# A change to a kernel

A Trainium2 kernel in raw Bass. Each change is traced through the code before it is run; then its result is given, and at the end why.

## The inputs

From the reference program:

~~~python
kernel_name = 'mk_macaron_d1_jaxref_r4_709d52'
~~~

The reference program's inputs, by name, type and shape:

~~~text
L0_attn_hidden_states: float32 [1, 2048, 512]
L0_attn_Wq: float32 [512, 768]
L0_attn_Wk: float32 [512, 768]
L0_attn_Wv: float32 [512, 768]
L0_attn_Wa: float32 [512, 6]
L0_attn_Wb: float32 [512, 6]
L0_attn_Wg: float32 [512, 768]
L0_attn_Wo: float32 [768, 512]
L0_attn_conv_q: float32 [768, 4]
L0_attn_conv_k: float32 [768, 4]
L0_attn_conv_v: float32 [768, 4]
L0_attn_rms_w: float32 [128]
L0_ffn_gate_w: float32 [8, 512]
L0_ffn_gate_b: float32 [8]
L0_ffn_bias: float32 [8]
L0_ffn_w1: float32 [8, 352, 512]
L0_ffn_b1: float32 [8, 352]
L0_ffn_w2: float32 [8, 512, 352]
L0_ffn_b2: float32 [8, 512]
~~~

## The kernel

This version passes the check below. Parts that the changes do not touch are left out, as marked.

~~~python
from contextlib import ExitStack
import numpy as np
import concourse.bass as bass
from concourse import mybir
F32, F16, I32 = mybir.dt.float32, mybir.dt.float16, mybir.dt.int32
ACT = mybir.ActivationFunctionType
ALU = mybir.AluOpType
AX = mybir.AxisListType.X
P = 128
T, D = 2048, 512
E, HID = 8, 352
NT = T // P
KD = D // P
KH = 3
LAST = HID - 2 * P
SLOT_TILES = (2 * T + E * (P - 1)) // P
FW = KD * HID + KH * D
HEADS = 6
PAIRS = HEADS // 2
KINDS = 6
TAPS = 4
CH = 512
NCH = T // CH
TPC = CH // P
HALO = TAPS - 1
NCOL = PAIRS * KINDS * P
NAB = 2 * HEADS
BLOCK = 1024
PIECES = (KD * NCOL + 2 * PAIRS * D) // BLOCK
OWN = 4
PIECE = BLOCK + NAB
STAGES = 3
WSCALE = 256.0
UNSCALE = 1.0 / WSCALE
EPS = 1e-5
MAGIC = 12582912.0
# ... lines 37 to 43 stand in the diff
    def __call__(self, ins):
        self.n += 1
        ins.then_inc(self.sem, 1)
        return self.n
    def wait(self, token=None):
        self.eng.wait_ge(self.sem, self.base + (self.n if token is None else token))
    def loop(self, lo, hi, per, body):
        start, self.n = self.base + self.n, 0
        with self.eng.Fori(lo, hi) as i:
            self.base = start + (i - lo) * per
            body(i)
            assert self.n == per, (self.n, per)
        self.base, self.n = start + (hi - lo) * per, 0
def build(nc, x_in, ffn_w, gate_wT, gate_bias, b1, att_w, conv, rms_w, turns, out):
    ctx = ExitStack()
    with ctx:
        def sb(name, shape, dt=F32):
            return ctx.enter_context(nc.sbuf_tensor(name, shape, dt))
        def sem(name):
            return ctx.enter_context(nc.semaphore(name))
# ... lines 64 to 72 stand in the diff
        before = sb("before", [P, P])
        headmean = sb("headmean", [P, P])
        sel = sb("sel", [44, 2, PAIRS, P], F16)
        desc = sb("desc", [P, NT, E])
        lane = sb("lane", [P, P])
        tokid = sb("tokid", [P, NT])
        lane16 = sb("lane16", [P, P], F16)
        tokid16 = sb("tokid16", [P, NT], F16)
        power = sb("power", [P, TPC, 2])
        restart = sb("restart", [P, E, NT])
        half_pi = sb("half_pi", [P, 1])
        epsc = sb("epsc", [P, 1])
        conv_sb = sb("conv_sb", [P, PAIRS, 4, TAPS])
        cang = sb("cang", [P, PAIRS, 2, TAPS])
        rms_sb = sb("rms_sb", [P, 2])
# ... lines 88 to 96 stand in the diff
        nt4 = sb("nt4", [P, 4, TPC])
        rstd = sb("rstd", [P, NCH, 2, TPC])
        ATT = PIECES * PIECE
        ARENA = 38800
        space = sb("space", [P, ATT + ARENA])
        att = space[:, 0:ATT].bitcast(F16).rearrange("p (q s w) -> p q s w", q=PIECES, s=2)
        class Layout:
            def __init__(self, at=0):
                self.at = at
            def __call__(self, shape, dt=F32, rows=P):
                n = int(np.prod(shape))
                words = n if dt != F16 else (n + 1) // 2
                v = space[0:rows, ATT + self.at:ATT + self.at + words]
                self.at += words
                assert self.at <= ARENA, self.at
                if dt != F32:
                    v = v.bitcast(dt)
                if len(shape) > 1:
                    names = " ".join("abcd"[:len(shape)])
                    v = v.rearrange(f"p ({names}) -> p {names}", **dict(zip("abcd", shape)))
                return v
# ... lines 118 to 120 left out
        lay = Layout(E * FW)
        b1_bc = lay([E * HID])
        moe_at = lay.at
        xg = lay([2, D])
        xh, xl = lay([2, D], F16), lay([2, D], F16)
        z = lay([2, HID])
        hact = lay([2, KH * P])
        hh, hl = lay([2, KH, P], F16), lay([2, KH, P], F16)
        yo = lay([2, D])
        late_at = lay.at
        lay = Layout(moe_at)
        lg_first = lay([NCH, TPC, D])
        xnT_first = lay([2, KD, P])
        lay2 = Layout(STAGES * FW - ATT)
        late = Layout(late_at)
# ... lines 136 to 150 stand in the diff
        wstage = Layout(-ATT)([STAGES, FW])
        lay = Layout()
        raw = lay([PAIRS, 4, CH + HALO])
        xTh, xTl = lay([KD, CH], F16), lay([KD, CH], F16)
        abt, abs_ = lay([CH], rows=44), lay([CH], rows=44)
        sigab = lay([CH], F16, rows=44)
        carry = lay([PAIRS, 2])
        msq, root_ = lay([TPC, 2]), lay([TPC, 2])
        rootb = lay([TPC, 2, P // 2])
# ... lines 160 to 166 stand in the diff
        vcon = lay([2, CH])
        tmp = lay([4, CH])
        res = lay([PAIRS, 2, CH])
        sqs = lay([2, CH])
        sqa = lay([CH])
        on = lay([2, CH])
        oh, ol = lay([2 * PAIRS, CH], F16), lay([2 * PAIRS, CH], F16)
        ob = lay([2, D])
        x1t = lay([2, D])
        x2t = lay([2, D])
        lay = Layout(WEND)
# ... lines 178 to 185 stand in the diff
        def w2(ph, part, c, ev):
            return wflat[ph][:, bass.ds(ev * (2 * FW) + (part * FW + KD * HID + c * D), D)]
        def w_proj(part, k, col):
            at = k * NCOL + col
            return att[:, at // BLOCK, part, at % BLOCK:at % BLOCK + P]
        def w_ab(part, k):
            return att[:, k, part, BLOCK:PIECE]
        def w_out(part, r):
            at = KD * NCOL + r * D
            return att[:, at // BLOCK, part, at % BLOCK:at % BLOCK + D]
# ... lines 196 to 200 left out
        w_ready = sem("w_ready")
        w_save = sem("w_save")
        w_back = sem("w_back")
        a_in = sem("a_in")
        a_hi, a_lo = sem("a_hi"), sem("a_lo")
        g_in = [sem(f"g_in{i}") for i in range(NCH)]
        s_rstd = sem("s_rstd")
        s_xn = sem("s_xn")
        g_out = [sem(f"g_out{i}") for i in range(NCH)]
# ... lines 210 to 216 left out
        s_ohs = sem("s_ohs")
        s_inv = sem("s_inv")
        s_route = sem("s_route")
        xg_in = [sem("xg_in0"), sem("xg_in1")]
# ... lines 221 to 235 stand in the diff
        c_bc, c_scan, c_sq, c_sqa, c_ssq = (sem(n) for n in ("c_bc", "c_scan", "c_sq", "c_sqa", "c_ssq"))
        c_ms, c_pow, c_rb, c_root = (sem(n) for n in ("c_ms", "c_pow", "c_rb", "c_root"))
        c_norm, c_out, c_ob, c_x2 = (sem(n) for n in ("c_norm", "c_out", "c_ob", "c_x2"))
        dve_on = sem("dve_on")
# ... lines 240 to 246 stand in the diff
            return ap[bass.ds(g * CH, CH), :].rearrange("(a p) d -> p a d", p=P)
        @block.sync
        def _(sp):
            for dst, src in ((gw[:, :, :], gate_wT.rearrange("(k p) e -> p k e", p=P)),
                             (gb[:, :, :], gate_bias.partition_broadcast(P)),
# ... lines 252 to 317 stand in the diff
                for par in (0, 1):
                    sp.wait_ge(x2_st[par], 16 * (TPC // 2) * chunks + 1)
            def expert_back(e):
# ... lines 321 to 338 stand in the diff
                fetch_group(1, g)
            out_tiles(NCH - 2)
            for i in (0, 1):
                x1_in(NCH - 1, i)
# ... lines 343 to 351 left out
                x1_in(NCH - 1, i)
            sp.wait_ge(c_out, NT + 1)
            for e in (3, 4):
                expert_back(e)
# ... lines 356 to 375 stand in the diff
            def seq(ins):
                ch(ins)
                ch.wait()
            def select(out_, in_, op, fill, base, pattern, per_row):
                seq(gp.affine_select(out=out_, in_=in_, compare_op=op, fill=fill, base=base, pattern=pattern,
                                     channel_multiplier=per_row))
            def count(out_, base, pattern, per_row):
                return gp.iota(out_, pattern=pattern, base=base, channel_multiplier=per_row,
                               allow_small_or_imprecise_dtypes=True)
            for buf, value in ((ident, 0.0), (ones, 1.0), (headmean, 1.0 / P), (sel, 0.0),
                               (half_pi, PI2 / 4), (epsc, EPS), (restart, 1.0), (power, -0.5)):
                seq(gp.memset(buf.ap(), value))
            seq(gp.memset(restart[:, :, 0:1], 0.0))
            seq(gp.memset(headmean[0:64, 64:128], 0.0))
            seq(gp.memset(headmean[64:128, 0:64], 0.0))
# ... lines 391 to 397 left out
            count(tokid[:, :], 0, [[P, NT]], 1).then_inc(consts, 1)
            gp.wait_ge(consts, 1)
            gp.dma_start(b1_bc, b1.partition_broadcast(P)).then_inc(b1_in[0], 16)
            for e in range(E):
                if e < STAGES:
                    gp.wait_ge(g_in[e + 1], 16)
                else:
                    gp.wait_ge(w_ready, e - STAGES + 1)
# ... lines 406 to 425 stand in the diff
            def add_squares(u):
                gp.wait_ge(c_sq, u + 1)
                gp.wait_ge(c_ssq, u + 1)
                gp.tensor_tensor(sqa, sqs[:, 0], sqs[:, 1], ALU.add).then_inc(c_sqa, 1)
            def apply_gate(u, p):
                gp.wait_ge(c_on, u + 2)
                for eo in (0, 1):
                    last = gp.tensor_tensor(on[:, eo], on[:, eo], sg[:, p, eo], ALU.mult)
                last.then_inc(c_gated, 1)
            def add_out(c, keep=False):
                for i in range(TPC):
                    n, j = TPC * c + i, 2 * c + i // 2
                    gp.wait_ge(c_ob, n + 3)
                    gp.wait_ge(x1t_in[i % 2], 16 * (j + 1))
                    if keep:
                        dst = x2_tail[:, i]
                    else:
# ... lines 443 to 463 stand in the diff
                root_of(3 * c)
                if c:
                    add_out(c - 1)
                add_squares(3 * c + 1)
                apply_gate(3 * c, 0)
                root_of(3 * c + 1)
                add_squares(3 * c + 2)
# ... lines 471 to 480 stand in the diff
                for k in range(KD):
                    last = pe.transpose(dst[:, k * P:(k + 1) * P], src[:, k * P:(k + 1) * P], ident[:, :])
                return last
            def products(dst, terms):
                for n, (a, b) in enumerate(terms):
                    last = pe.matmul(dst, a, b, start=(n == 0), stop=(n == len(terms) - 1))
                return last
            def score_group(ph, g):
                o = NT * ph
                def xt(n):
                    pe.wait_ge(s_xn, o + n + 1)
                    pe.wait_ge(s_xtc, o + n + 1)
                    transpose4(bank[n % 2], lg[ph][:, n // TPC, n % TPC]).then_inc(s_xt, 1)
                def score(n):
                    pe.wait_ge(s_xtc, o + n + 3)
                    products(bank[2][:, n * E:(n + 1) * E],
                             [(xnT[ph][:, n % 2, k, :], gw[:, k, :]) for k in range(KD)]).then_inc(s_gate, 1)
# ... lines 498 to 502 left out
            def route(ph):
                pe.wait_ge(s_onehot, ph + 1)
                chosen = M8.rearrange("p a b -> p (a b)")
                products(bank[3][:, 0:NT * E], [(before[:, :], chosen)])
# ... lines 507 to 513 stand in the diff
                def xt(t, j, par):
                    pe.wait_ge(xg_in[par], 16 * (g - par * ph + j + 1))
                    pe.wait_ge(m_xl, o + t + 1)
                    transpose4(bank[par], xg[:, par]).then_inc(m_xt, 1)
                def up(t, par):
                    ev = pe.value_load(tile_exp[0:1, bass.ds(t, 1)], min_val=0, max_val=E - 1)
                    pe.wait_ge(m_xl, o + t + 3)
                    pe.wait_ge(m_zb, o + t + 1)
                    products(bank[2 + par][:, 0:HID],
                             [(a[:, par, k * P:(k + 1) * P], w1(ph, part, k, ev))
                              for k in range(KD) for a, part in ((xh, 0), (xh, 1), (xl, 0))]).then_inc(m_z, 1)
                    return ev
                def ht(t, par):
                    pe.wait_ge(m_h, o + t + 3)
                    pe.wait_ge(m_hl, o + t + 1)
                    for c in range(KH):
                        last = pe.transpose(bank[4 + par][:, c * P:(c + 1) * P], hact[:, par, c * P:(c + 1) * P], ident[:, :])
                    last.then_inc(m_ht, 1)
                def down(t, par):
                    ev = pe.value_load(tile_exp[0:1, bass.ds(t, 1)], min_val=0, max_val=E - 1)
                    pe.wait_ge(m_hl, o + t + 3)
                    pe.wait_ge(m_yo, o + t + 1)
# ... lines 536 to 538 left out
                pe.wait_ge(s_route, ph + 1)
                xt(0, 0, 0)
                if ph == 0:
                    pe.wait_ge(w_ready, E)
# ... lines 543 to 570 left out
            def logits(c):
                pe.wait_ge(c_xl, TPC * (c + 1))
                products(bank[6][0:NAB, :],
                         [(w_ab(part, k), x[:, k, :])
                          for k in range(KD) for part, x in ((0, xTh), (1, xTh), (0, xTl))]).then_inc(c_ab, 1)
            def project(c, p, between={}):
                for kind in range(KINDS):
# ... lines 578 to 582 left out
                    products(bank[kind % 3][:, :],
                             [(w_proj(part, k, col), x[:, k, :])
                              for k in range(KD) for part, x in ((0, xTh), (1, xTh), (0, xTl))]).then_inc(c_proj, 1)
            def spread(c, p):
# ... lines 587 to 589 left out
                products(bank[4][:, :], [(sel[:, 0, p, :], sigab)]).then_inc(c_bc, 1)
            def mean_square(u):
                pe.wait_ge(c_sqa, u + 2)
                for i in range(TPC):
                    last = products(bank[7][:, 2 * i:2 * i + 2], [(sqa[:, i * P:(i + 1) * P], heads)])
                last.then_inc(c_ssq, 1)
            def spread_roots(u):
                pe.wait_ge(c_rb, u + 1)
                pe.wait_ge(c_on, u + 1)
                for i in range(TPC):
                    last = products(bank[5][:, i * P:(i + 1) * P],
                                    [(rootb[:, i].rearrange("p h c -> p (h c)"), ident[:, :])])
                last.then_inc(c_root, 1)
# ... lines 603 to 612 left out
            def project_last(c):
                def part(i, units, start, stop):
                    terms = [(a[:, r, i * P:(i + 1) * P], w_out(w, r)) for r in units for a, w in ((oh, 0), (oh, 1), (ol, 0))]
                    for n, (a, b) in enumerate(terms):
                        last = pe.matmul(bank[LAST_BANKS[i]][:, :], a, b, start=start and n == 0, stop=stop and n == len(terms) - 1)
# ... lines 618 to 652 left out
            for s, n in ((s_gate, 2), (m_xt, 2), (m_z, 2), (m_ht, 2), (m_y, 2), (c_xt, 2), (c_ssq, 1), (c_out, 1), (c_root, 1)):
                pe.sem_inc(s, n)
# ... lines 655 to 660 left out
            pe.wait_ge(a_lo, PIECES + 1)
# ... lines 662 to 677 left out
        def _(act):
            ch = Chain(act, actc)
            def split_high(e):
                act.wait_ge(w_in[e % STAGES], 16 * (e // STAGES + 1))
                act.activation(wexp[:, e, 0:FW], wstage[:, e % STAGES], ACT.Copy, scale=WSCALE).then_inc(w_hi, 1)
# ... lines 683 to 696 left out
            def slots(ph):
                o = SLOT_TILES * ph
                def x_high(t, par):
                    act.wait_ge(m_xt, o + t + 3)
                    act.wait_ge(m_z, o + t + 1)
                    act.activation(xh[:, par], bank[par][:, :], ACT.Copy).then_inc(m_xh, 1)
                def silu(t, par):
                    act.wait_ge(m_zb, o + t + 3)
                    act.wait_ge(m_ht, o + t + 1)
                    act.activation(hact[:, par, 0:HID], z[:, par], ACT.Silu).then_inc(m_h, 1)
                def h_high(t, par):
                    act.wait_ge(m_ht, o + t + 3)
                    act.wait_ge(m_y, o + t + 1)
                    act.activation(hh[:, par].rearrange("p a b -> p (a b)"), bank[4 + par][:, 0:KH * P], ACT.Copy).then_inc(m_hh, 1)
                def piece(q):
                    act.wait_ge(a_in, 16 * (q + 1))
                    act.activation(att[:, bass.ds(q, 1), 0, :].rearrange("p a w -> p (a w)"), apiece, ACT.Copy, scale=WSCALE).then_inc(a_hi, 1)
                def step(t, par):
                    h_high(t, par)
                    silu(t + 1, 1 - par)
                    x_high(t + 2, par)
                x_high(0, 0)
                silu(0, 0)
                x_high(1, 1)
                split = 0 if ph else PIECES
                if split:
                    with act.Fori(0, split) as j:
                        step(2 * j, 0)
                        step(2 * j + 1, 1)
                        piece(j)
                with act.Fori(split, SLOT_TILES // 2 - 1) as j:
                    step(2 * j, 0)
                    step(2 * j + 1, 1)
                t = SLOT_TILES - 3
                step(t, 0)
                h_high(t + 1, 1)
                silu(t + 2, 0)
                h_high(t + 2, 0)
# ... lines 735 to 743 left out
            def logits_tanh(c):
                act.wait_ge(c_ab, c + 1)
                act.activation(abt[0:NAB], bank[6][0:NAB, :], ACT.Tanh, scale=0.5 * UNSCALE).then_inc(c_th, 1)
# ... lines 747 to 751 left out
            def evacuate(c, p, kinds):
                u = PAIRS * c + p
                for kind in kinds:
                    act.wait_ge(c_proj, KINDS * u + kind + 1)
                    if kind < 4:
                        act.wait_ge(c_conv, u + 1)
                        act.activation(raw[:, p, kind, HALO:], bank[kind % 3][:, :], ACT.Copy, scale=UNSCALE).then_inc(c_ev, 1)
                    else:
                        act.wait_ge(c_norm, u + 1)
                        act.activation(sg[:, p, kind - 4], bank[kind % 3][:, :], ACT.Silu, scale=UNSCALE).then_inc(c_ev, 1)
            def trig(u):
# ... lines 763 to 765 left out
                ch.wait()
# ... lines 767 to 771 left out
            def repeat_roots(u):
                act.wait_ge(c_pow, u + 1)
                act.wait_ge(c_root, u + 1)
                act.activation(rootb, root_.unsqueeze(3).to_broadcast([P, TPC, 2, P // 2]), ACT.Copy).then_inc(c_rb, 1)
            def gate_high(c, p):
                act.wait_ge(c_gated, PAIRS * c + p + 1)
                act.wait_ge(c_out, TPC * c + 1)
                for eo in (0, 1):
                    last = act.activation(oh[:, 2 * p + eo], on[:, eo], ACT.Copy)
                last.then_inc(c_oh, 1)
            def squares(u, p):
                act.wait_ge(c_scan, u + 2)
                act.wait_ge(c_sqa, u + 1)
                for eo in (0, 1):
                    last = act.activation(sqs[:, eo], res[:, p, eo], ACT.Square)
                last.then_inc(c_sq, 1)
# ... lines 788 to 832 left out
            def out_tiles(c, banks=(6, 7, 6, 7)):
                for i in range(TPC):
# ... lines 835 to 837 left out
                    act.activation(ob[:, i % 2], bank[banks[i]][:, :], ACT.Copy, scale=UNSCALE).then_inc(c_ob, 1)
            for s, n in ((s_xtc, 2), (m_h, 2), (c_ev, 3), (c_ob, 2)):
                act.sem_inc(s, n)
# ... lines 841 to 875 left out
        def _(v):
            ch = Chain(v, dve)
            def seq(ins):
                ch(ins)
                ch.wait()
            def inv_std(par, done):
# ... lines 882 to 894 left out
                v.scalar_tensor_tensor(rstd[:, par, 1], mv[:, :, 0], -0.5, y, ALU.mult, ALU.mult).then_inc(done, 1)
            def stats(rows):
                for i in range(TPC):
                    ch(v.bn_stats(bst[:, i], rows[:, i]))
                ch.wait()
            def split_low(e):
# ... lines 901 to 905 left out
                v.scalar_tensor_tensor(wexp[:, e, FW:2 * FW], wstage[:, e % STAGES], WSCALE, wexp[:, e, 0:FW],
                                       ALU.mult, ALU.subtract).then_inc(w_ready, 1)
            def group_stats(ph, g, kept=False):
# ... lines 909 to 911 left out
                else:
                    v.wait_ge(g_in[g], 16 * (ph + 1))
# ... lines 914 to 918 left out
            def route(ph):
# ... lines 920 to 937 left out
                v.tensor_tensor(dm, k1, m1, ALU.subtract).then_inc(s_dm, 1)
# ... lines 939 to 942 left out
                v.tensor_tensor(M8, OH1, OH2, ALU.add).then_inc(s_onehot, 1)
# ... lines 944 to 946 left out
                v.tensor_scalar(ghalf[:, 0], th, -0.25, 0.25, ALU.mult, ALU.add)
                v.tensor_scalar(ghalf[:, 1], th, 0.25, 0.25, ALU.mult, ALU.add)
# ... lines 949 to 951 left out
                seq(v.tensor_tensor_scan(SC.rearrange(flat), restart[:, :, :].rearrange(flat), CE.rearrange(flat), 0.0, ALU.mult, ALU.add))
                ch(v.tensor_tensor(EX, SC, CE, ALU.subtract))
                seq(v.tensor_scalar(tl, SC[:, :, NT - 1], float(P - 1), None, ALU.add))
                round_down(tl, tl, st8)
                seq(v.tensor_tensor_scan(en, one8, tl, 0.0, ALU.mult, ALU.add))
                seq(v.tensor_tensor(st8, en, tl, ALU.subtract))
                seq(v.tensor_scalar(base8, st8, float(P), None, ALU.mult))
                seq(v.tensor_tensor(EX, EX, eb(base8), ALU.add))
                seq(v.tensor_tensor(QP, bank[3][:, 0:NT * E].rearrange("p (a b) -> p a b", b=E),
                                    EX.rearrange("p e t -> p t e"), ALU.add))
# ... lines 962 to 968 stand in the diff
                for k in (0, 1):
                    ch(v.tensor_tensor(OHlo[ph][:, k], lo16[:, k].unsqueeze(2).to_broadcast([P, NT, P]),
# ... lines 971 to 977 stand in the diff
                last.then_inc(s_ohs, 1)
                seq(v.tensor_tensor(cmp, lane[:, 0:SLOT_TILES].unsqueeze(2).to_broadcast([P, SLOT_TILES, E]),
                                    en.unsqueeze(1).to_broadcast([P, SLOT_TILES, E]), ALU.is_ge))
                seq(v.reduce_sum(evf, cmp, AX))
# ... lines 982 to 989 stand in the diff
            def slots(ph):
                o = SLOT_TILES * ph
                def x_low(t, par):
                    v.wait_ge(m_xh, o + t + 1)
                    v.tensor_tensor(xl[:, par], bank[par][:, :], xh[:, par], ALU.subtract).then_inc(m_xl, 1)
                def add_bias(t, par):
                    ev = v.value_load(tile_exp[0:1, bass.ds(t, 1)], min_val=0, max_val=E - 1)
                    v.wait_ge(m_z, o + t + 3)
                    v.wait_ge(m_h, o + t + 1)
                    v.scalar_tensor_tensor(z[:, par], bank[2 + par][:, 0:HID], UNSCALE, b1_bc[:, bass.ds(ev * HID, HID)],
                                           ALU.mult, ALU.add).then_inc(m_zb, 1)
                def h_low(t, par):
                    v.wait_ge(m_hh, o + t + 1)
                    v.tensor_tensor(hl[:, par].rearrange("p a b -> p (a b)"), bank[4 + par][:, 0:KH * P],
# ... lines 1004 to 1011 stand in the diff
                                           att[:, bass.ds(q, 1), 0, :].rearrange("p a w -> p (a w)"), ALU.mult, ALU.subtract).then_inc(a_lo, 1)
                def step(t, j, par):
                    h_low(t, par)
# ... lines 1015 to 1017 left out
                for g in range(NCH):
                    v.wait_ge(g_out[g], 16 * (ph + 1))
# ... lines 1020 to 1025 left out
                split = 0 if ph else PIECES
                if split:
                    with v.Fori(0, split) as j:
# ... lines 1029 to 1031 left out
                with v.Fori(split, SLOT_TILES // 2 - 1) as j:
                    step(2 * j, j, 0)
                    step(2 * j + 1, j, 1)
                t = SLOT_TILES - 3
                step(t, t // 2, 0)
                h_low(t + 1, 1)
                add_bias(t + 2, 0)
# ... lines 1039 to 1054 stand in the diff
                for i in range(TPC):
                    v.wait_ge(c_xh, TPC * c + i + 1)
                    v.tensor_tensor(xTl[:, :, i * P:(i + 1) * P], bank[i % 3][:, :].rearrange("p (k c) -> p k c", k=KD),
                                    xTh[:, :, i * P:(i + 1) * P], ALU.subtract).then_inc(c_xl, 1)
            def sigmoids(c):
                v.wait_ge(c_th, c + 1)
                v.tensor_scalar(abs_[0:NAB], abt[0:NAB], 0.5, 0.5, ALU.mult, ALU.add).then_inc(c_sig, 1)
            def sigmoids_low(c):
                v.wait_ge(c_sgh, c + 1)
                v.tensor_tensor(sigab[32:32 + NAB], abs_[0:NAB], sigab[0:NAB], ALU.subtract).then_inc(c_sgl, 1)
            def angles(c, p, between=lambda: None):
                u = PAIRS * c + p
                v.wait_ge(c_ev, KINDS * u + 2 + 3)
                seq(v.tensor_scalar(ang, raw[:, p, 0, 0:CH], cang[:, p, 0, 0:1], None, ALU.mult))
                for kind, j in [(0, 1), (0, 2), (0, 3), (1, 0), (1, 1), (1, 2), (1, 3)]:
                    seq(v.scalar_tensor_tensor(ang, raw[:, p, kind, j:j + CH], cang[:, p, kind, j:j + 1], ang, ALU.mult, ALU.add))
                seq(v.tensor_scalar(rnd, ang, MAGIC, MAGIC, ALU.add, ALU.subtract))
                v.tensor_tensor(frac, ang, rnd, ALU.subtract).then_inc(c_frac, 1)
# ... lines 1073 to 1076 left out
                for j in range(1, TAPS):
                    for eo in (0, 1):
                        ch.wait(ch.n - 1)
                        ch(v.scalar_tensor_tensor(vcon[:, eo], raw[:, p, 2 + eo, j:j + CH], conv_sb[:, p, 2 + eo, j:j + 1],
                                                  vcon[:, eo], ALU.mult, ALU.add))
                ch.wait()
                v.tensor_copy(raw[:, p, :, 0:HALO], raw[:, p, :, CH:CH + HALO]).then_inc(c_conv, 1)
            def recur(c, p):
# ... lines 1085 to 1089 left out
                ch.wait()
# ... lines 1091 to 1094 left out
                ch.wait(ch.n - 2)
                ch(v.tensor_tensor(tmp[:, 0], tmp[:, 0], tmp[:, 1], ALU.subtract))
                ch.wait(ch.n - 1)
                ch(v.tensor_tensor(tmp[:, 2], tmp[:, 2], tmp[:, 3], ALU.add))
                ch.wait(ch.n - 1)
                v.tensor_tensor_scan(res[:, p, 0], bank[4][:, :], tmp[:, 0], carry[:, p, 0:1], ALU.mult, ALU.add)
                ch.wait()
                v.tensor_tensor_scan(res[:, p, 1], bank[4][:, :], tmp[:, 2], carry[:, p, 1:2], ALU.mult, ALU.add).then_inc(c_scan, 1)
                v.wait_ge(c_scan, u + 2)
                seq(v.tensor_copy(carry[:, p, :], res[:, p, :, CH - 1]))
            def gate(c, p):
# ... lines 1106 to 1116 left out
                for eo in (0, 1):
                    ch.wait(ch.n - 1)
                    ch(v.tensor_copy(oh[:, 2 * p + eo], on[:, eo]))
                ch.wait(ch.n - 1)
                v.tensor_tensor(ol[:, 2 * p], on[:, 0], oh[:, 2 * p], ALU.subtract)
                ch.wait()
                v.tensor_tensor(ol[:, 2 * p + 1], on[:, 1], oh[:, 2 * p + 1], ALU.subtract).then_inc(c_norm, 1)
            def normalise_unit(c, p):
# ... lines 1125 to 1127 left out
                for eo in (0, 1):
                    last = v.scalar_tensor_tensor(on[:, eo], res[:, p, eo], rms_sb[:, eo:eo + 1], bank[5][:, :], ALU.mult, ALU.mult)
                last.then_inc(c_on, 1)
            def gate_low(c, p):
                v.wait_ge(c_oh, PAIRS * c + p + 1)
                v.tensor_tensor(ol[:, 2 * p], on[:, 0], oh[:, 2 * p], ALU.subtract)
                v.tensor_tensor(ol[:, 2 * p + 1], on[:, 1], oh[:, 2 * p + 1], ALU.subtract).then_inc(c_norm, 1)
            def chunk(c, first, last):
# ... lines 1136 to 1157 left out
                if not last:
                    sigmoids(c + 1)
                if last:
# ... lines 1161 to 1163 left out
                if last:
                    group_stats(1, 2)
            for s, n in ((m_xl, 2), (m_zb, 2), (m_hl, 2), (m_yo, 2), (a_lo, 1),
                         (c_conv, 3), (c_norm, 3), (c_on, 1), (c_scan, 1)):
                v.sem_inc(s, n)
            for g in range(NCH):
                group_stats(0, g)
            for e in range(OWN):
                split_low(e)
# ... lines 1173 to 1186 stand in the diff
            seq(v.memset(sigab, 0.0))
            chunk_stats(0)
            chunk_low(0)
            sigmoids(0)
            sigmoids_low(0)
            chunk(0, True, False)
            ch.loop(1, NCH - 1, CHUNK_STEPS, lambda c: chunk(c, False, False))
            chunk(NCH - 1, False, True)
            gate(NCH - 1, 2)
# ... lines 1196 to 1206 stand in the diff
    def given(name):
        return np.asarray(inputs["L0_" + name])
    w1 = given("ffn_w1").transpose(2, 0, 1).reshape(KD, P, E, HID).transpose(2, 1, 0, 3).reshape(E, P, KD * HID)
    w2 = np.zeros((E, KH * P, D), np.float32)
    w2[:, 0:HID] = given("ffn_w2").transpose(0, 2, 1)
    w2[:, HID] = given("ffn_b2")
    w2 = w2.reshape(E, KH, P, D).transpose(0, 2, 1, 3).reshape(E, P, KH * D)
# ... lines 1214 to 1218 left out
    wo = given("attn_Wo").reshape(PAIRS, P, 2, D).transpose(1, 0, 2, 3)
    blocks = np.concatenate([cols.reshape(KD, P, NCOL).transpose(1, 0, 2).reshape(P, -1), wo.reshape(P, -1)], 1)
    att_w = np.zeros((PIECES, P, PIECE), np.float32)
# ... lines 1222 to 1227 left out
    turn = np.tile(freq / (2 * np.pi), 2)
# ... lines 1229 to 1246 left out
~~~

## The check

Each version is built for the chip and then run in the instruction-level simulator with its race detector on. The run must end, and the outputs must be finite and agree with the reference within bounds. A version can fail by a data race, a semaphore race, a deadlock, NaN or inf, wrong values, a read of memory that it has not written, or a refusal by the build. The simulator fills memory that was never written with NaN and refuses most reads of bytes that still belong to an earlier tile.

## Change 1, to the kernel above

~~~diff
--- before.py
+++ after.py
@@ -37,7 +37,10 @@
 RSQRT_SEED = float(0x5F3759DF)
 PI2 = float(2 * np.pi)
 LAST_BANKS = (6, 3, 4, 7)
-CHUNK_STEPS = 102
+CHUNK_STEPS = 98
+HI_PAD = SLOT_TILES + 1
+GSCALE = 2048.0
+BEHIND = 4
 class Chain:
     def __init__(self, eng, sem):
         self.eng, self.sem, self.base, self.n = eng, sem, 0, 0
@@ -64,9 +67,7 @@
         def dram(name, shape, dt=F32):
             return nc.dram_tensor(name, shape, dt).ap()
         xn_rows = dram("xn_rows", (T, D))
-        slot_out = dram("slot_out", (SLOT_TILES * P, D))
-        x1_rows = dram("x1_rows", (T, D))
-        x2_rows = dram("x2_rows", (T, D))
+        x_rows = dram("x_rows", (T + P, D))
         w_saved = dram("w_saved", (E, P, 2 * FW), F16)
         ident = sb("ident", [P, P])
         ones = sb("ones", [P, P])
@@ -88,9 +89,10 @@
         turns_sb = sb("turns_sb", [P, 2])
         gw = sb("gw", [P, KD, E])
         gb = sb("gb", [P, 2, E])
-        pos_i = sb("pos_i", [P, 2, NT], I32)
         ghalf = sb("ghalf", [P, 2, NT])
-        slot_tok = sb("slot_tok", [P, SLOT_TILES], I32)
+        slot_src = sb("slot_src", [P, SLOT_TILES], I32)
+        slot_dst = sb("slot_dst", [P, SLOT_TILES], I32)
+        slot_gate = sb("slot_gate", [P, SLOT_TILES])
         tile_exp = sb("tile_exp", [P, SLOT_TILES], I32)
         mv = sb("mv", [P, TPC, 2])
         bst = sb("bst", [P, TPC, 6])
@@ -136,15 +138,21 @@
         OHlo, OHhi = [], []
         for at in (lay2, late):
             OHlo.append(at([2, NT, P], F16))
-            OHhi.append(at([2, NT, SLOT_TILES + 1], F16))
+            OHhi.append(at([2, NT, HI_PAD], F16))
+        OHtok = [lay2([2, NT, HI_PAD], F16)]
         assert lay2.at <= 0
-        apiece = Layout(late_at)([PIECE])
-        lay = Layout(max(late.at, lay.at))
+        lay = Layout(late_at)
+        apiece = lay([PIECE])
+        OHgate = [lay([2, 2 * NT, HI_PAD], F16)]
+        lay = Layout(max(late.at, moe_at + NCH * TPC * D + 2 * KD * P))
         S, S2, OH1, OH2, KEY, M8, QP = (lay([NT, E]) for _ in range(7))
         CE, SC, EX = (lay([E, NT]) for _ in range(3))
         m1, m2, k1, dm, th = (lay([NT]) for _ in range(5))
         posf, hi_f, lo_f = (lay([2, NT]) for _ in range(3))
         hi16, lo16 = (lay([2, NT], F16) for _ in range(2))
+        gscaled = lay([2, NT])
+        gpart = lay([2, 2, NT], F16)
+        unused = lay([SLOT_TILES])
         tl, en, st8, base8, one8 = (lay([E]) for _ in range(5))
         cmp = lay([SLOT_TILES, E])
         evf = lay([SLOT_TILES])
@@ -160,7 +168,7 @@
         assert lay.at <= WEND - 2 * D
         lay = Layout(WEND - 2 * D)
         xnt = lay([2, D])
-        yg = lay([TPC, 2, D])
+        lay([TPC, 2, D])
         xgrp = lay([TPC, D])
         sg = lay([PAIRS, 2, CH])
         ang, rnd, frac, sn, af, cs = (lay([CH]) for _ in range(6))
@@ -178,8 +186,9 @@
         lg = [lg_first, lay([NCH, TPC, D])]
         xnT = [xnT_first, Layout(WEND - 2 * D)([2, KD, P])]
         x2_tail = lay([TPC, D])
-        rows_last = [lg[1][:, g] for g in range(NCH - 1)] + [x2_tail]
-        yg_last = lay([NT, 2, D])
+        OHtok.append(lay([2, NT, HI_PAD], F16))
+        OHgate.append(lay([2, 2 * NT, HI_PAD], F16))
+        assert lay.at <= E * FW
         bank = [ctx.enter_context(nc.psum_tensor(f"bank{i}", [P, 512], F32)) for i in range(8)]
         def w1(ph, part, k, ev):
             return wflat[ph][:, bass.ds(ev * (2 * FW) + (part * FW + k * HID), HID)]
@@ -221,15 +230,15 @@
         m_xt, m_z, m_ht, m_y = (sem(n) for n in ("m_xt", "m_z", "m_ht", "m_y"))
         m_xh, m_h, m_hh = (sem(n) for n in ("m_xh", "m_h", "m_hh"))
         m_xl, m_zb, m_hl, m_yo = (sem(n) for n in ("m_xl", "m_zb", "m_hl", "m_yo"))
-        m_yst = [sem("m_yst0"), sem("m_yst1")]
+        s_gates = sem("s_gates")
+        s_slotg = sem("s_slotg")
+        x_copied = sem("x_copied")
+        x_added = sem("x_added")
+        yo_free = sem("yo_free")
         dve = sem("dve")
         pool = sem("pool")
         actc = sem("actc")
         cg_in = sem("cg_in")
-        yg_in = [sem(f"yg_in{i}") for i in range(4)]
-        yl_in = [sem(f"yl_in{i}") for i in range(NT)]
-        c_comb = sem("c_comb")
-        x1_st = sem("x1_st")
         c_rstd, c_xn, c_xt, c_xh, c_xl = (sem(n) for n in ("c_rstd", "c_xn", "c_xt", "c_xh", "c_xl"))
         c_ab, c_th, c_sig, c_sgh, c_sgl = (sem(n) for n in ("c_ab", "c_th", "c_sig", "c_sgh", "c_sgl"))
         c_proj, c_ev, c_frac, c_trig, c_conv = (sem(n) for n in ("c_proj", "c_ev", "c_frac", "c_trig", "c_conv"))
@@ -240,7 +249,7 @@
         c_on, c_gated, c_oh = (sem(n) for n in ("c_on", "c_gated", "c_oh"))
         x1t_in = [sem("x1t_in0"), sem("x1t_in1")]
         x2_st = [sem("x2_st0"), sem("x2_st1")]
-        f_out, f_comb = sem("f_out"), sem("f_comb")
+        f_out = sem("f_out")
         zero_init = sem("zero_init")
         block = ctx.enter_context(nc.Block())
         def rows4(ap, g):
@@ -252,66 +261,50 @@
                              (conv_sb[:, :, :, :], conv), (rms_sb[:, :], rms_w), (turns_sb[:, :], turns)):
                 sp.dma_start(dst, src).then_inc(params, 16)
             for par in (0, 1):
-                sp.sem_inc(m_yst[par], 1)
                 sp.sem_inc(x2_st[par], 1)
             def fetch_group(ph, g):
-                sp.dma_start(lg[ph][:, g], rows4(x2_rows if ph else x_in, g)).then_inc(g_in[g], 16)
+                sp.dma_start(lg[ph][:, g], rows4(x_rows if ph else x_in, g)).then_inc(g_in[g], 16)
             def store_group(ph, g):
                 sp.wait_ge(s_xn, NT * ph + TPC * (g + 1))
                 sp.dma_start(rows4(xn_rows, g), lg[ph][:, g]).then_inc(g_out[g], 16)
-            def slots(ph):
-                def store(t, par):
-                    sp.wait_ge(m_yo, SLOT_TILES * ph + t + 3)
-                    sp.dma_start(slot_out[bass.ds(t * P, P), :], yo[:, par]).then_inc(m_yst[par], 16)
-                def turn(j, pieces, keep=False):
+            def slot_weights():
+                def turn(j, keep=False):
                     if keep:
                         sp.dma_start(w_saved[bass.ds(j, 1), :, :].rearrange("a p w -> p (a w)"),
                                      wexp[:, bass.ds(j, 1), :].rearrange("p a w -> p (a w)")).then_inc(w_save, 16)
-                    if pieces:
-                        sp.wait_ge(a_lo, j + 1)
-                        sp.dma_start(apiece, att_w[bass.ds(j, 1), :, :].rearrange("a p w -> p (a w)")).then_inc(a_in, 16)
-                    store(2 * j, 0)
-                    store(2 * j + 1, 1)
-                split = 0 if ph else PIECES
-                if split:
-                    sp.wait_ge(s_inv, 1)
-                    sp.wait_ge(w_ready, E)
-                    for g in range(NCH):
-                        sp.wait_ge(g_out[g], 16)
-                    with sp.Fori(0, E) as j:
-                        turn(j, True, True)
-                    with sp.Fori(E, split) as j:
-                        turn(j, True)
-                with sp.Fori(split, SLOT_TILES // 2) as j:
-                    turn(j, False)
-                store(SLOT_TILES - 1, 0)
-            def outputs_stored(ph):
-                for par in (0, 1):
-                    sp.wait_ge(m_yst[par], 16 * (ph + 1) * (SLOT_TILES // 2 + 1 - par) + 1)
+                    sp.wait_ge(a_lo, j + 1)
+                    sp.dma_start(apiece, att_w[bass.ds(j, 1), :, :].rearrange("a p w -> p (a w)")).then_inc(a_in, 16)
+                sp.wait_ge(s_slotg, 1)
+                sp.wait_ge(w_ready, E)
+                with sp.Fori(0, E) as j:
+                    turn(j, True)
+                with sp.Fori(E, PIECES) as j:
+                    turn(j)
+            def slots_added(ph):
+                sp.wait_ge(x_added, 16 * SLOT_TILES * (ph + 1))
             for g in range(NCH):
                 fetch_group(0, g)
             for g in range(NCH):
                 store_group(0, g)
-            slots(0)
-            outputs_stored(0)
+            for g in range(NCH):
+                sp.dma_start(x_rows[g * CH:(g + 1) * CH, :], x_in[g * CH:(g + 1) * CH, :]).then_inc(x_copied, 16)
+            sp.dma_start(x_rows[T:T + P, :], x_in[0:P, :]).then_inc(x_copied, 16)
+            slot_weights()
+            slots_added(0)
             def group_in(c):
-                sp.dma_start(xgrp, rows4(x_in, c)).then_inc(cg_in, 16)
-            def group_out(c):
-                sp.wait_ge(c_comb, TPC * (c + 1))
-                sp.dma_start(rows4(x1_rows, c), xgrp).then_inc(x1_st, 16)
+                sp.dma_start(xgrp, rows4(x_rows, c)).then_inc(cg_in, 16)
             def next_group_in(c):
-                sp.wait_ge(x1_st, 16 * c)
                 sp.wait_ge(c_xn, TPC * c)
                 group_in(c)
             def x1_in(c, i):
                 n = TPC * c + i
                 sp.wait_ge(c_x2, n + 1)
-                sp.dma_start(x1t[:, i % 2], x1_rows[bass.ds(n * P, P), :]).then_inc(x1t_in[i % 2], 16)
+                sp.dma_start(x1t[:, i % 2], x_rows[bass.ds(n * P, P), :]).then_inc(x1t_in[i % 2], 16)
             def out_tiles(c):
                 for i in range(TPC):
                     n = TPC * c + i
                     sp.wait_ge(c_x2, n + 3)
-                    sp.dma_start(x2_rows[bass.ds(n * P, P), :], x2t[:, i % 2]).then_inc(x2_st[i % 2], 16)
+                    sp.dma_start(x_rows[bass.ds(n * P, P), :], x2t[:, i % 2]).then_inc(x2_st[i % 2], 16)
                     if i + 2 < TPC:
                         x1_in(c, i + 2)
             def x2_stored(chunks):
@@ -321,18 +314,14 @@
                 sp.dma_start(wexp2[:, e], w_saved[e, :, :]).then_inc(w_back, 16)
             sp.wait_ge(w_save, 16 * E)
             group_in(0)
-            group_out(0)
             next_group_in(1)
-            group_out(1)
             for c in range(1, NCH - 1):
                 next_group_in(c + 1)
                 for i in (0, 1):
                     x1_in(c - 1, i)
                 out_tiles(c - 1)
-                group_out(c + 1)
             for i in (0, 1):
                 x1_in(NCH - 2, i)
-            sp.wait_ge(x1_st, 16 * NCH)
             sp.wait_ge(c_xn, TPC * NCH)
             x2_stored(NCH - 2)
             for g in range(NCH - 2):
@@ -356,20 +345,13 @@
             sp.wait_ge(c_x2, NT + 2)
             sp.dma_start(b1_bc, b1.partition_broadcast(P)).then_inc(b1_in[1], 16)
             store_group(1, NCH - 1)
+            sp.dma_start(rows4(x_rows, NCH - 1), x2_tail).then_inc(x_copied, 16)
             sp.wait_ge(s_gate, 2 * NT + 2)
             expert_back(7)
-            for g in range(NCH - 1):
-                sp.wait_ge(g_out[g], 16 * 2)
-                sp.dma_start(rows_last[g], rows4(x2_rows, g)).then_inc(g_in[g], 16)
-            slots(1)
-            outputs_stored(1)
-            for g in range(NCH - 1):
-                sp.wait_ge(f_comb, TPC * (g + 1))
-                sp.dma_start(rows4(out, g), rows_last[g]).then_inc(f_out, 16)
-            for n in range(NT - TPC, NT):
-                sp.wait_ge(f_comb, n + 1)
-                sp.dma_start(out[bass.ds(n * P, P), :], x2_tail[:, n % TPC]).then_inc(f_out, 16)
-            sp.wait_ge(f_out, 16 * (NCH - 1 + TPC))
+            slots_added(1)
+            for g in range(NCH):
+                sp.dma_start(out[g * CH:(g + 1) * CH, :], x_rows[g * CH:(g + 1) * CH, :]).then_inc(f_out, 16)
+            sp.wait_ge(f_out, 16 * NCH)
         @block.gpsimd
         def _(gp):
             ch = Chain(gp, pool)
@@ -406,20 +388,28 @@
                 gp.dma_start(wstage[:, e % STAGES], ffn_w[e, :, :]).then_inc(w_in[e % STAGES], 16)
             def gather(dst, rows, index, done):
                 gp.indirect_dma_start(dst, None, rows, bass.IndirectOffsetOnAxis(ap=index, axis=0)).then_inc(done, 16)
+            def scatter_add(ph, t):
+                n = SLOT_TILES * ph + t
+                if n:
+                    gp.wait_ge(x_added, 16 * n)
+                    gp.sem_inc(yo_free, 1)
+                gp.wait_ge(m_yo, n + 3)
+                gp.indirect_dma_start(x_rows, bass.IndirectOffsetOnAxis(ap=slot_dst[:, t:t + 1], axis=0), yo[:, t % 2], None,
+                                      compute_op=ALU.add).then_inc(x_added, 16)
             def slots(ph):
                 gp.wait_ge(s_route, ph + 1)
                 for g in range(NCH):
                     gp.wait_ge(g_out[g], 16 * (ph + 1))
-                for t in range(SLOT_TILES):
-                    gp.wait_ge(m_xt, SLOT_TILES * ph + t + 1)
-                    gather(xg[:, t % 2], xn_rows, slot_tok[:, t:t + 1], xg_in[t % 2])
-            def fetch_outputs(c):
-                for i in range(TPC):
-                    n = TPC * c + i
-                    if c:
-                        gp.wait_ge(c_comb, n - TPC + 1)
-                    for k in (0, 1):
-                        gather(yg[:, i, k], slot_out, pos_i[:, k, n:n + 1], yg_in[i])
+                for t in range(SLOT_TILES + BEHIND):
+                    if t < SLOT_TILES:
+                        gp.wait_ge(m_xt, SLOT_TILES * ph + t + 1)
+                        gather(xg[:, t % 2], xn_rows, slot_src[:, t:t + 1], xg_in[t % 2])
+                    if t == BEHIND:
+                        gp.wait_ge(x_copied, 16 * (NCH + 1 + ph))
+                        for par in (0, 1):
+                            gp.wait_ge(x2_st[par], 16 * (TPC // 2) * (NCH - 1) * ph + 1)
+                    if t >= BEHIND:
+                        scatter_add(ph, t - BEHIND)
             def root_of(u):
                 gp.wait_ge(c_ms, u + 1)
                 gp.tensor_tensor(root_, msq, power[:, :, :], ALU.pow).then_inc(c_pow, 1)
@@ -443,21 +433,14 @@
                         gp.wait_ge(x2_st[i % 2], 16 * j + 1)
                         dst = x2t[:, i % 2]
                     gp.tensor_tensor(dst, ob[:, i % 2], x1t[:, i % 2], ALU.add).then_inc(c_x2, 1)
-            def outputs_stored(ph):
-                for par in (0, 1):
-                    gp.wait_ge(m_yst[par], 16 * (ph + 1) * (SLOT_TILES // 2 + 1 - par) + 1)
+            gp.sem_inc(yo_free, 2)
             gp.sem_inc(c_x2, 2)
             gp.sem_inc(c_sqa, 1)
             slots(0)
-            outputs_stored(0)
-            gp.wait_ge(w_save, 16 * E)
-            fetch_outputs(0)
             for c in range(NCH):
                 if c:
                     apply_gate(3 * c - 2, 1)
                     root_of(3 * c - 1)
-                if c < NCH - 1:
-                    fetch_outputs(c + 1)
                 if c:
                     apply_gate(3 * c - 1, 2)
                 add_squares(3 * c)
@@ -471,10 +454,6 @@
             root_of(3 * NCH - 1)
             add_out(NCH - 1, True)
             slots(1)
-            outputs_stored(1)
-            for n in range(NT):
-                for k in (0, 1):
-                    gather(yg_last[:, n, k], slot_out, pos_i[:, k, n:n + 1], yl_in[n])
         @block.tensor
         def _(pe):
             def transpose4(dst, src):
@@ -507,7 +486,11 @@
                 products(bank[4][:, 0:NT * E], [(ones[:, :], chosen)]).then_inc(s_count, 1)
                 pe.wait_ge(s_ohs, ph + 1)
                 products(bank[5][:, 0:SLOT_TILES],
-                         [(OHlo[ph][:, k, t, :], OHhi[ph][:, k, t, 0:SLOT_TILES]) for k in (0, 1) for t in range(NT)]).then_inc(s_inv, 1)
+                         [(OHlo[ph][:, k, t, :], OHtok[ph][:, k, t, 0:SLOT_TILES]) for k in (0, 1) for t in range(NT)]).then_inc(s_inv, 1)
+                pe.wait_ge(s_gates, ph + 1)
+                products(bank[7][:, 0:SLOT_TILES],
+                         [(OHlo[ph][:, k, t, :], OHgate[ph][:, k, half * NT + t, 0:SLOT_TILES])
+                          for k in (0, 1) for half in (0, 1) for t in range(NT)]).then_inc(s_slotg, 1)
             def slots(ph):
                 o = SLOT_TILES * ph
                 g = (SLOT_TILES // 2 + 1) * ph
@@ -962,7 +945,6 @@
                 for k, oh_ in ((0, OH1), (1, OH2)):
                     seq(v.tensor_tensor(KEY, QP, oh_, ALU.mult))
                     seq(v.reduce_sum(posf[:, k], KEY, AX))
-                ch(v.tensor_copy(pos_i[:, :, :], posf))
                 round_down(hi_f, posf, lo_f)
                 ch(v.tensor_copy(hi16, hi_f))
                 seq(v.scalar_tensor_tensor(lo16, hi_f, -float(P), posf, ALU.mult, ALU.add))
@@ -971,7 +953,7 @@
                                        lane16[:, :].unsqueeze(1).to_broadcast([P, NT, P]), ALU.is_equal))
                     seq(v.tensor_tensor(OHhi[ph][:, k, :, 0:SLOT_TILES], hi16[:, k].unsqueeze(2).to_broadcast([P, NT, SLOT_TILES]),
                                         lane16[:, 0:SLOT_TILES].unsqueeze(1).to_broadcast([P, NT, SLOT_TILES]), ALU.is_equal))
-                    last = v.tensor_tensor(OHhi[ph][:, k, :, 0:SLOT_TILES], OHhi[ph][:, k, :, 0:SLOT_TILES],
+                    last = v.tensor_tensor(OHtok[ph][:, k, :, 0:SLOT_TILES], OHhi[ph][:, k, :, 0:SLOT_TILES],
                                            tokid16[:, :].unsqueeze(2).to_broadcast([P, NT, SLOT_TILES]), ALU.mult)
                     if k == 0:
                         ch(last)
@@ -982,8 +964,25 @@
                 seq(v.tensor_scalar(tile_exp[:, :], evf, float(E - 1), None, ALU.min))
                 if ph == 0:
                     split_low(OWN + 1)
+                seq(v.tensor_scalar(gscaled, ghalf[:, :, :], GSCALE, None, ALU.mult))
+                seq(v.tensor_copy(gpart[:, 0], gscaled))
+                seq(v.tensor_tensor(gpart[:, 1], gscaled, gpart[:, 0], ALU.subtract))
                 v.wait_ge(s_inv, ph + 1)
-                v.tensor_copy(slot_tok[:, :], bank[5][:, 0:SLOT_TILES]).then_inc(s_route, 1)
+                ch(v.tensor_scalar(unused, bank[5][:, 0:SLOT_TILES], 0.0, tokid[:, 0:1], ALU.is_ge, ALU.mult))
+                v.tensor_scalar(slot_src[:, :], bank[5][:, 0:SLOT_TILES], float(T), float(T - 1), ALU.add, ALU.min).then_inc(s_route, 1)
+                for g in range(NCH):
+                    v.wait_ge(g_out[g], 16 * (ph + 1))
+                for k in (0, 1):
+                    for half in (0, 1):
+                        last = v.tensor_tensor(OHgate[ph][:, k, half * NT:(half + 1) * NT, 0:SLOT_TILES], OHhi[ph][:, k, :, 0:SLOT_TILES],
+                                               gpart[:, half, k].unsqueeze(2).to_broadcast([P, NT, SLOT_TILES]), ALU.mult)
+                        if k + half < 2:
+                            ch(last)
+                last.then_inc(s_gates, 1)
+                ch.wait()
+                seq(v.scalar_tensor_tensor(slot_dst[:, :], bank[5][:, 0:SLOT_TILES], float(T), unused, ALU.add, ALU.add))
+                v.wait_ge(s_slotg, ph + 1)
+                seq(v.tensor_copy(slot_gate[:, :], bank[7][:, 0:SLOT_TILES]))
                 if ph == 0:
                     for e in range(OWN + 2, E):
                         split_low(e)
@@ -1004,8 +1003,9 @@
                                     hh[:, par].rearrange("p a b -> p (a b)"), ALU.subtract).then_inc(m_hl, 1)
                 def y_out(t, j, par):
                     v.wait_ge(m_y, o + t + 3)
-                    v.wait_ge(m_yst[par], 16 * ((SLOT_TILES // 2 + 1 - par) * ph + j) + 1)
-                    v.tensor_scalar(yo[:, par], bank[6 + par][:, :], UNSCALE, None, ALU.mult).then_inc(m_yo, 1)
+                    v.wait_ge(yo_free, o + t + 1)
+                    v.tensor_scalar(yo[:, par], bank[6 + par][:, :], UNSCALE / GSCALE, slot_gate[:, bass.ds(t, 1)],
+                                    ALU.mult, ALU.mult).then_inc(m_yo, 1)
                 def piece(q):
                     v.wait_ge(a_hi, q + 1)
                     v.scalar_tensor_tensor(att[:, bass.ds(q, 1), 1, :].rearrange("p a w -> p (a w)"), apiece, WSCALE,
@@ -1039,16 +1039,8 @@
                 y_out(t + 1, t // 2, 1)
                 h_low(t + 2, 0)
                 y_out(t + 2, t // 2 + 1, 0)
-            def combine(g, rows, outputs, arrived, done):
-                for i in range(TPC):
-                    n = TPC * g + i
-                    arrived(i)
-                    seq(v.scalar_tensor_tensor(rows[:, i], outputs[:, i, 0], ghalf[:, 0, bass.ds(n, 1)], rows[:, i], ALU.mult, ALU.add))
-                    v.scalar_tensor_tensor(rows[:, i], outputs[:, i, 1], ghalf[:, 1, bass.ds(n, 1)], rows[:, i], ALU.mult, ALU.add).then_inc(done, 1)
             def chunk_stats(c):
                 v.wait_ge(cg_in, 16 * (c + 1))
-                combine(c, xgrp, yg, lambda i: v.wait_ge(yg_in[i], 32 * (c + 1)), c_comb)
-                v.wait_ge(c_comb, TPC * (c + 1))
                 stats(xgrp)
                 inv_std(0, c_rstd)
             def chunk_low(c):
@@ -1173,14 +1165,13 @@
             v.wait_ge(consts, 1)
             v.wait_ge(params, 16 * 5)
             ch(v.tensor_copy(lane16[:, :], lane[:, :]))
-            ch(v.tensor_copy(tokid16[:, :], tokid[:, :]))
+            ch(v.tensor_scalar(tokid16[:, :], tokid[:, :], -float(T), None, ALU.add))
             route(0)
             for p in range(PAIRS):
                 for kind in (0, 1):
                     ch(v.tensor_scalar(cang[:, p, kind], conv_sb[:, p, kind], turns_sb[:, kind:kind + 1], None, ALU.mult))
             slots(0)
-            for par in (0, 1):
-                v.wait_ge(m_yst[par], 16 * (SLOT_TILES // 2 + 1 - par) + 1)
+            v.wait_ge(x_added, 16 * SLOT_TILES)
             v.wait_ge(w_save, 16 * E)
             v.memset(raw[:, :, :, 0:HALO], 0.0)
             v.memset(carry, 0.0)
@@ -1196,11 +1187,6 @@
             group_stats(1, 3, True)
             route(1)
             slots(1)
-            for g in range(NCH):
-                if g < NCH - 1:
-                    v.wait_ge(g_in[g], 16 * 3)
-                combine(g, rows_last[g], yg_last[:, TPC * g:TPC * (g + 1)],
-                        lambda i: v.wait_ge(yl_in[TPC * g + i], 32), f_comb)
 def kernel(**inputs):
     import concourse.bacc as bacc
     from concourse.bass_utils import run_bass_kernel_spmd as run
~~~

### Trace

1. Hunks in order.
 - CHUNK_STEPS goes from 102 to 98; HI_PAD, GSCALE and BEHIND are new.
 - slot_out, x1_rows and x2_rows become one DRAM tensor x_rows of T+P rows.
 - pos_i and slot_tok go; slot_src, slot_dst and slot_gate come.
 - Arena: OHtok, OHgate, gscaled, gpart and unused are added; yg becomes an anonymous filler; yg_last goes.
 - Semaphores: m_yst, yg_in, yl_in, c_comb, x1_st and f_comb go; s_gates, s_slotg, x_copied, x_added and yo_free come.
 - SP: slot stores removed, x_in copied into x_rows, final DRAM copy to `out`.
 - Pool: scatter_add trails the gathers by four; fetch_outputs and the w_save wait go.
 - PE: s_inv reads OHtok; a gate product goes into bank 7.
 - DVE: slot indices and gates in route, scaling in y_out, combine removed.

2. Slot arithmetic. SLOT_TILES = 5112//128 = 39 and HI_PAD = 40. tokid16 now holds token − 2048, from −2048 to −1, all exact in fp16. A used slot sums to token − T in bank 5. An empty slot sums to ±0, so `ALU.is_ge` against 0.0 gives 1, and `tokid[:, 0:1]` (pattern start 0, one per partition) makes `unused` = p. So slot_dst is the token or T+p, and slot_src is the token or min(2048, 2047). The largest destination is 2175 and x_rows has 2176 rows: in bounds.

3. Can one scatter name a row twice? The Trainium skill's DMA page warns that duplicate indices in one accumulating scatter lose addends. Slots of one tile belong to one expert, since segments are rounded up to P, and a token's two choices are different experts; dump rows differ by p. Indices are unique in each DMA. Across DMAs, `gp.wait_ge(x_added, 16 * n)` precedes each issue, so no two adds overlap. Closed.

4. Are the yo buffers safe? yo_free starts at 2, and scatter n adds 1 after x_added ≥ 16n. y_out(n) needs n+1, which is reached when scatter n−1 starts, so scatter n−2 has landed. n=0 and 1 pass at once; n=2 needs 3, reached after scatter 0. At the phase seam, global tile 39 uses yo[0], last used by tile 38; yo_free 40 proves only 37 done. The seam is closed by DVE's `v.wait_ge(x_added, 16 * SLOT_TILES)` after slots(0). Tile 40 needs 41, set after x_added ≥ 16·39; tile 41 needs 42, after scatter 39. The m_yo wait n+3 counts the initial 2 plus n+1 outputs.

5. Deadlock between gathers and scatters? At index n+5 Pool needs xt(n+3) for its gather, then releases y_out(n+2). At n=0, gather 5 needs transposes 0 to 3, and scatter 0 needs y_out(0). xt(n+3) needs gather n+3 and x_low(n+1). Pool reaches gather n+3 past scatters only up to n−2, thus y_out(n−2). If x_low(n+4) precedes y_out(n+2), its gather follows scatter n−1 only. PE's and DVE's step bodies are partly left out, but down(n+1) needs only y_out(n−1), so either placement of xt(n+3) around it has no backward edge. The last indices, 39 to 42, carry scatters alone. No cycle appears.

6. x_copied: five SP copies in phase 0 make 80, equal to 16·(4+1+0); the x2_tail store makes 96 for phase 1. Both waits are full totals. x2_st needs 16·2·3+1 = 97 per parity in phase 1: three stored chunks, two tiles each, plus the initial 1. Matches.

7. x_rows reuse. group_in follows slots_added(0). out_tiles overwrites a row after c_x2 n+3, whose add waited for that row's x1t_in, and the chunk's group read had already fed those values. Phase-1 scatters follow s_route, after DVE consumed all fetched groups. The x2_tail store touches chunk 3 only. The final copy follows x_added ≥ 16·78. Dump rows are initialised from x_in.

8. Aliasing in phase 0. lay2 starts at 8832−12432 = −3600; OHlo 2048, OHhi 640 and OHtok 640 end at −272: the assert holds. These lie in att, so pieces must wait for PE; `sp.wait_ge(s_slotg, 1)` follows the last of those products. late_at = 31680, so OHgate[0] is 32716 to 33996, inside lg_first group 3 (32512 to 34560). DVE waits every g_out before writing it, and PE's transposes of lg precede s_inv. apiece also lies over lg_first, but it loads only after s_slotg, which inherits those g_out waits.

9. Phase 1. If WEND is E*FW − ATT = 11120 (its line is left out), lg[1] ends at 19312, x2_tail at 21360, OHtok[1] at 22000 and OHgate[1] at 23280, within 23552. They cover frac, sn, af and cs, consumed before DVE reaches route(1). The assert guards the upper end.

10. Bank 7. The phase-0 product precedes any down. In phase 1, ACT's last read precedes c_ob, then c_x2, then group_stats, then s_gates. The first slot write is down(1), waiting on m_hl from DVE's h_low, queued after the chained slot_gate copy. Bank 5 likewise: ht(1) needs hact, behind m_zb, which DVE issues after slot_dst. PE waits s_gates while DVE waits g_out; SP's stores need s_xn, and the SP waits ahead of the last phase-1 store need c_out and c_x2, all already raised. No cycle.

11. DVE hazards. gscaled reads ghalf, written without an increment. The Trainium skill warns that a same-engine read straight after the write can be stale; here many `seq` completions on this FIFO engine stand between. gpart halves are chained, and OHhi was chained before OHtok. `ch.wait()` before slot_dst covers `unused`. slot_dst reaches Pool through m_yo, issued later on DVE. slot_src carries s_route itself.

12. Values. Gate times 2048 is at most about 1024 and splits into two fp16 parts; 64 matmuls rebuild it, and y_out divides by GSCALE. Empty slots get gate 0 and finite y. The removed combine held one `seq` per tile, four per chunk: 102−4 = 98 is right.

13. Legality and space. The scatter is on Pool with fp32 on both sides, where accumulate is allowed. The tensor_scalar ops read at most one PSUM tensor. PSUM is not touched by Pool. SBUF: space 204928 bytes plus visible small tensors of about 7080 gives 212008, under about 212,800; the net growth is 184 bytes. Route temporaries from 35584 need about 1980 words, under 38800.

14. Removed waits. xgrp is no longer rewritten or stored, so the c_xn wait suffices for its reload. Pool's w_save wait guarded yg only; SP and DVE still wait w_save. No reader of the deleted names remains in the printed lines.

15. No fault found. The riskiest access is the accumulating scatter into x_rows beside its reuse as residual; `gp.wait_ge(x_added, 16 * n)` and the x_copied wait order the adds, and the waits of steps 6 and 7 close the reuse. Residual doubt lies in the left-out step bodies. The forecast is a pass.

Verdict before the run: it passes the check (chance of passing: 85 in 100).

### Result

The version passed the check. It also gave the right result on a Trainium2 chip.

## Why change 1 passed

A near version failed with a data race:

~~~text
RaceCondition: Single-core race (core 0)
READ(space) without proper synchronization with prior op WRITE(space) that updates g_in1 to 32, but this READ only waited on g_in1 >= 16. The prior op is SDMA packets on HWDGE queue of SP (qSPDynamicHW) engines 0,1,2,3,4,5,6,7,8,9,10,11,12,13,14,15 (#61 on engine 0).
Prior Instruction I-170 :  SP DMACopy out=[dt.float32@space_set+25600:[[51232, 128], [512, 4], [1, 512]]] in=[dt.float32@x_rows_set+262144:[[512, 128], [65536, 4], [1, 512]]] queue=qSPDynamicHW mode=Copy oob_is_err=True cce_op=AluOpType.bypass single_packet=False ant_dge_precooked=True  update:S[g_in1]+=16
[cut]
~~~

From that version to this one:

~~~diff
--- before.py
+++ after.py
@@ -169,4 +169,5 @@
         lay = Layout(WEND - 2 * D)
         xnt = lay([2, D])
+        lay([TPC, 2, D])
         xgrp = lay([TPC, D])
         sg = lay([PAIRS, 2, CH])
~~~

The easiest break is the space that `yg` leaves behind. The line that holds is `lay([TPC, 2, D])`, which reserves the same 4096 words without a name.

The message gives row 51232 and offset 25600 for group 1. Less ATT = 12432, that is 13168 in the arena, so `lg[1]` starts at 11120. With the filler, groups 0 and 1 (11120 to 15216) lie in unused words, group 2 lies exactly on `xgrp`, and `sg` starts at 17264.

Without it, `xgrp` moves to 11120 and `sg` to 13168, exactly where group 1 lands. `fetch_group(1, g)` for the first two groups waits for `c_xn` and stored x2 rows. The first covers the last read of `xgrp`; neither orders the last chunk's uses of `sg`.

The message names that SP write, raising g_in1 to 32, and a later READ that waited only for 16. The reader is cut: likely a gate product such as Pool's `on[:, eo], sg[:, p, eo]`; Pool waited `g_in[e + 1]` only at 16.

The deciding rule, from the message and the waits in the code: a read of bytes that a DMA writes must be ordered with that DMA, in this kernel either after its completion count or, for a read of the earlier contents, before it, by a wait of the DMA's issuer that covers the read, as `c_xn` does for `xgrp`. The addresses come from the code.

The trace in hindsight. The forecast was right. The reuse of `x_rows` closes properly in steps 3, 6 and 7, but the trace noted the "anonymous filler" in step 1 and never said what it protects.

Step 9 is false: "They cover frac, sn, af and cs". Only `OHtok[1]` and `OHgate[1]` do. `lg[1]` covers the filler, `xgrp` and 2048 words of `sg` (17264 to 19312); `x2_tail` covers the rest of `sg`, `ang` and `rnd`. Its reason, DVE's order before `route(1)`, does not order SP's fetches of groups 0 and 1.

The message confirms step 9's assumed WEND = 11120. Step 5 rested on left-out step bodies; the pass settles its deadlock doubt for the simulator, and the chip run completed too.

To carry over. When a change removes a buffer from a hand-placed overlay, recompute the addresses of everything placed after it, and check each DMA into the later overlay against the last reader of the bytes now beneath it.
